# A change to a kernel

A Trainium2 kernel in raw Bass. Each change is traced through the code before it is run; then its result is given, and at the end why.

## The inputs

From the reference program:

~~~python
kernel_name = 'mk_decoder_postln_d1_seqx_r8_cbb2b7'
~~~

The reference program's inputs, by name, type and shape:

~~~text
x: float32 [32, 128, 128]
ctx_1024: float32 [32, 128, 128]
mask_Bx1xSxS2_bk1: bool [32, 1, 128, 128]
L0_attn_w_in: float32 [812, 128]
L0_attn_w_out: float32 [128, 256]
L0_attn_dt_bias: float32 [4]
L0_attn_D: float32 [4]
L0_xattn_Wq: float32 [128, 128]
L0_xattn_bq: float32 [128]
L0_xattn_Wk: float32 [128, 128]
L0_xattn_bk: float32 [128]
L0_xattn_Wv: float32 [128, 128]
L0_xattn_bv: float32 [128]
L0_xattn_Wo: float32 [128, 128]
L0_xattn_bo: float32 [128]
L0_ffn_gate_w: float32 [16, 128]
L0_ffn_gate_bias: float32 [16]
L0_ffn_Wg: float32 [16, 64, 128]
L0_ffn_Wu: float32 [16, 64, 128]
L0_ffn_Wd: float32 [16, 128, 64]
L0_ffn_Ws_g: float32 [128, 128]
L0_ffn_Ws_u: float32 [128, 128]
L0_ffn_Ws_d: float32 [128, 128]
~~~

## The kernel

This version passes the check below. Parts that the changes do not touch are left out, as marked.

~~~python
from contextlib import ExitStack
import concourse.bass as bass
from concourse import mybir
F32 = mybir.dt.float32
F32R = mybir.dt.float32r
BF16 = mybir.dt.bfloat16
U8 = mybir.dt.uint8
ALU = mybir.AluOpType
ACT = mybir.ActivationFunctionType
AX_X = mybir.AxisListType.X
P = 128
NSEQ = 32
# ... lines 13 to 15 left out
D_INNER = 256
HEADS = 4
HD = D_INNER // HEADS
# ... lines 19 to 39 left out
class Sem:
    def __init__(self, ctx, nc, name, n=1, by=1):
        self.sem = ctx.enter_context(nc.semaphore(name))
        self.n, self.by = n, by
    def prime(self, eng):
        eng.sem_inc(self.sem, 2 * self.n * self.by)
    def at(self, g, k=0):
        return (g * self.n + (2 * self.n + k + 1)) * self.by
class DmaSem:
    def __init__(self, ctx, nc, name, dmas=1):
        self.sem = [ctx.enter_context(nc.semaphore(f"{name}{k}")) for k in range(2)]
        self.step = 16 * dmas
    def prime(self, eng):
        for s in self.sem:
            eng.sem_inc(s, self.step)
    def at(self, g, par):
        return g * (self.step // 2) + self.step * (4 - par) // 2
# ... lines 57 to 77 left out
def statistics(dve, g, done, passed, res, stats, mv):
# ... lines 79 to 82 left out
    dve.sem_inc(passed, 1)
# ... lines 84 to 100 left out
def projection_tensors(ctx, nc, t):
    def sb(name, shape, dt=F32):
        return ctx.enter_context(nc.sbuf_tensor(name, shape, dt))
    def sem(name, n=1):
        return Sem(ctx, nc, name, n)
# ... lines 106 to 114 left out
    a.dram = [nc.dram_tensor(n, (2, 2, KEPT, P, 2 * P), BF16, kind="Internal").ap() for n in ("q_scratch", "k_scratch")]
    a.first = sb("q_stack0", [P, 2, XH // 2, 2 * P], BF16), sb("k_stack0", [P, 2, XH // 2, 2 * P], BF16)
    a.ones = ctx.enter_context(nc.semaphore("k_stack0_ones"))
# ... lines 118 to 179 left out
    sp.dma_start(rows[:, 3 * which].rearrange("h p t -> p h t"), part[:, 0, :].rearrange("p (h t) -> p h t", h=2)).then_inc(done, 16)
def stack(sp, a, par, half, which, tile):
    rows = a.dram[which][par, half].rearrange("r (e j c) t -> j r e (c t)", e=XD, j=2)
    again = AGAIN[which]
    for j in range(2):
        for r, src in ((0, rows[j]), (KEPT, rows[j][again:again + NP - KEPT])):
            n = (KEPT, NP - KEPT)[r == KEPT]
            sp.dma_start(tile[64 * j + r * XD:64 * j + (r + n) * XD, half, :, :].rearrange("p c t -> p (c t)"),
                         src.rearrange("r e x -> (r e) x")).then_inc(a.stacked[which][half].sem[par], 16)
def mixer_output(pe, t, g, bank):
    pe.wait_ge(t["y_gated"].sem, t["y_gated"].at(g, 1))
    pe.wait_ge(t["x1_res"].sem, t["x1_res"].at(g - 1, 0))
    for b in range(GS):
        for k in range(2):
            mm = pe.matmul(bank[:, b * P:(b + 1) * P], t["y"][:, k, b * P:(b + 1) * P], t["w_out"][:, k, :],
                           start=(k == 0), stop=(k == 1))
    mm.then_inc(t["out_mm"].sem, 1)
def mixer(nc, t, d, psum, a):
    with ExitStack() as ctx:
        def sb(name, shape, dt=F32):
            return ctx.enter_context(nc.sbuf_tensor(name, shape, dt))
        def sem(name, n=1, by=1):
            return Sem(ctx, nc, name, n, by)
        ident, ident32, norm_c = t["ident"], t["ident32"], t["norm_c"]
        xT = t["x2"]
        w_feat = sb("w_feat", [P, 2, 4, P], F32R)
        w_z = sb("w_z", [P, 2, D_INNER], F32R)
        w_x = sb("w_x", [P, 2, D_INNER], F32R)
        w_dx = sb("w_dx", [P, 2, D_INNER], F32R)
        w_out = t["w_out"]
        upto = sb("upto", [P, P])
        phase = sb("phase", [P, 1])
        soft = sb("soft", [P, NSEQ, 2 * HEADS])
        gate = sb("gate", [P, NSEQ, HEADS])
        ngate = sb("ngate", [P, NSEQ, HEADS])
        shares = sb("shares", [P, 2, NSEQ, HEADS])
        gamma, beta = shares[:, 0], sb("beta", [P, NSEQ, HEADS])
        decay = sb("decay", [P, NSEQ, HEADS])
        alpha = sb("alpha", [P, NSEQ, HEADS])
        upto_s = sb("neg_sums", [P, NSEQ, HEADS])
        sum_rows = sb("sum_rows", [P, P])
        half_dt = sb("half_dt", [P, NSEQ, HEADS])
        th = sb("th", [P, NSEQ, ROT])
        w_loaded, const = sem("w_loaded", 1, 16), sem("const")
        wprep = sem("wprep")
        expo = sb("expo", [P, 2, HEADS, P])
        xhl = sb("xhl", [P, 2, 2, GS, P], F32R)
        prev = sb("prev", [P, 2, D_INNER])
        turns = sb("turns", [P, GS, HEADS, 2, ROT])
        ang, frac = sb("ang", [P, 2, GT]), sb("frac", [P, 2, GT])
        trig = sb("trig", [P, 2, GT])
        whole = trig
        s_hi, s_lo = sem("x_hi"), sem("x_lo")
        s_coef, s_share, s_alpha = (ctx.enter_context(nc.semaphore(n)) for n in ("exponents_pool", "shares_pool", "alpha_ready"))
        s_turns, s_theta, s_ang = sem("turns_ready", 2), sem("theta_mm", 2), sem("ang_ready", 2)
        s_whole, s_frac, s_trig = sem("whole_ready", 2), sem("frac_ready", 2), sem("trig_ready", 2)
        s_feat = sem("feat_mm", 6)
        s_hiz = sem("feat_act", 4)
        s_prod = sem("feat_dve", 8)
        s_row = [sem(f"row_loaded{b}", 1, 16) for b in range(GS)]
        s_sel = sem("row_causal", GS)
        s_sums, s_summed = (ctx.enter_context(nc.semaphore(n)) for n in ("sums_mm", "sums_copied"))
        s_stored = ctx.enter_context(nc.semaphore("rows_stored"))
        pool_passed = ctx.enter_context(nc.semaphore("mixer_pool_passed"))
        rows_dram = nc.dram_tensor("sum_rows_scratch", (NSEQ * HEADS, P), F32, kind="Internal").ap()
        rows = sb("rows", [P, GS, HEADS, P])
        s_xx = sem("x_mm", 2)
        s_g = sem("g_mm", 2 * GS)
        s_exp = sem("expo_ready", GS * HEADS)
        s_xg, s_w = sem("xg_ready", 4), sem("w_ready", 2)
        s_prev = [sem(f"prev_loaded{q}", 1, 16) for q in range(2)]
        sp_passed = ctx.enter_context(nc.semaphore("mixer_sp_passed"))
        s_later = ctx.enter_context(nc.semaphore("later_shares"))
        s_mix = sem("mix_ready", GS)
# ... lines 254 to 259 stand in the diff
        pair = t["pair"]
        HALVES = (slice(0, NSEQ // 2), slice(NSEQ // 2, NSEQ))
        def angles(act, g):
            for k in range(2):
                act.wait_ge(s_theta.sem, s_theta.at(g, k))
                act.wait_ge(s_frac.sem, s_frac.at(g - 1, k))
                act.activation(ang[:, k, :], (P0, P1)[k][:, :], ACT.Identity, bias=phase[:, 0:1]).then_inc(s_ang.sem, 1)
        def sines(act, g):
            for k in range(2):
                act.wait_ge(s_frac.sem, s_frac.at(g, k))
                act.wait_ge(s_prod.sem, s_prod.at(g - 1, 3))
                act.activation(trig[:, k, :], frac[:, k, :], ACT.Sin, scale=TWO_PI).then_inc(s_trig.sem, 1)
        def split_hi(act, g, par):
            act.wait_ge(s_y.sem, s_y.at(g - 2, 3))
            act.sem_inc(act_passed, 1)
            act.activation(xhl[:, par, 0], xT[:, bass.ds(g * GS, GS), :], ACT.Copy).then_inc(s_hi.sem, 1)
        def steps_of(pool, g):
            pool.wait_ge(s_theta.sem, s_theta.at(g - 1, 1))
            for cs in range(2):
                pool.tensor_tensor(turns[:, :, :, cs, :],
                                   bc(th[:, bass.ds(g * GS, GS), None, :], [P, GS, HEADS, ROT]),
                                   bc(half_dt[:, bass.ds(g * GS, GS), :, None], [P, GS, HEADS, ROT]),
                                   ALU.mult).then_inc(s_turns.sem, 1)
        def fractions(dve, g):
            dve.wait_ge(s_ang.sem, s_ang.at(g, 1))
            dve.wait_ge(s_prod.sem, s_prod.at(g - 1, 3))
            dve.tensor_scalar(whole[:, :, :], ang[:, :, :], ROUND, -ROUND, ALU.add, ALU.add).then_inc(s_whole.sem, 2)
            dve.wait_ge(s_whole.sem, s_whole.at(g, 1))
            dve.wait_ge(s_trig.sem, s_trig.at(g - 1, 1))
            dve.tensor_tensor(frac[:, :, :], ang[:, :, :], whole[:, :, :], ALU.subtract).then_inc(s_frac.sem, 2)
        def split_lo(dve, g, par):
            dve.wait_ge(s_hi.sem, s_hi.at(g))
            dve.tensor_tensor(xhl[:, par, 1], xT[:, bass.ds(g * GS, GS), :], xhl[:, par, 0].bitcast(F32),
                              ALU.subtract)\
                .then_inc(s_lo.sem, 1)
        def theta(pe, g):
            pe.wait_ge(s_turns.sem, s_turns.at(g, 1))
            for k in range(2):
                pe.wait_ge(s_prod.sem, s_prod.at(g - 1, 6 + k))
                for b in range(GS):
                    mm = pe.matmul((P0, P1)[k][:, b * P:(b + 1) * P],
                                   turns[:, b, 2 * k:2 * k + 2, :, :].rearrange("p h c r -> p (h c r)"),
                                   upto[:, :], start=True, stop=True)
                mm.then_inc(s_theta.sem, 1)
        def features(pe, g, par, cs):
            pe.wait_ge(s_lo.sem, s_lo.at(g))
            freed = [(s_ang, 0), (s_ang, 1), (s_prod, 1), (s_prod, 3), (s_prod, 4), (s_prod, 5)]
            for c in cs:
                bank = (P0, P1)[c % 2]
                pe.wait_ge(freed[c][0].sem, freed[c][0].at(g, freed[c][1]))
                m = (P, P, PLAIN, PLAIN, P, P)[c]
                w = w_feat[:, :, c, 0:m] if c < 4 else w_z[:, :, (c - 4) * P:(c - 3) * P]
                for n, (i, v) in enumerate(((0, 0), (0, 1), (1, 0))):
                    mm = pe.matmul(bank[0:m, :], w[:, i, :], xhl[:, par, v], start=(n == 0), stop=(n == 2))
                mm.then_inc(s_feat.sem, 1)
        def exponents(pool, half):
            dec = decay[:, HALVES[half], :]
            pool.tensor_tensor(dec, dec, soft[:, HALVES[half], 0:4], ALU.mult).then_inc(s_coef, 1)
        def coefficients(pool, half):
            seqs, dt = HALVES[half], soft[:, HALVES[half], 0:4]
            pool.tensor_tensor(gamma[:, seqs, :], gate[:, seqs, :], dt, ALU.mult).then_inc(s_share, 1)
            pool.wait_ge(s_share, 3 * half + 1)
            pool.tensor_tensor(ngate[:, seqs, :], dt, gamma[:, seqs, :], ALU.subtract).then_inc(s_share, 1)
        def sums(pe, half, bank):
            dec = decay[:, HALVES[half], :].rearrange("p b h -> p (b h)")
            pe.wait_ge(s_coef, half + 1)
            pe.matmul(bank[64 * half:64 * half + 64, 0:P], dec, upto[:, :], start=True, stop=True)
            pe.matmul(bank[:, P:P + 64], upto[:, :], dec, start=True, stop=True).then_inc(s_sums, 1)
        def sums_out(act, half, bank):
            rows_of = slice(64 * half, 64 * half + 64)
            act.wait_ge(s_sums, half + 1)
            act.activation(sum_rows[rows_of, :], bank[rows_of, 0:P], ACT.Copy).then_inc(s_summed, 1)
            act.activation(upto_s[:, HALVES[half], :].rearrange("p b h -> p (b h)"), bank[:, P:P + 64], ACT.Copy, scale=-1.0)\
                .then_inc(s_summed, 1)
        def store_sums(sp, half):
            rows_of = slice(64 * half, 64 * half + 64)
            sp.wait_ge(s_summed, 2 * half + 1)
            sp.dma_start(rows_dram[rows_of, :], sum_rows[rows_of, :]).then_inc(s_stored, 16)
        def load_row(sp, g, b):
            sp.wait_ge(s_exp.sem, s_exp.at(g - 1, HEADS * b + HEADS - 1))
            sp.dma_start(rows[:, b, :, :], rows_dram[bass.ds((g * GS + b) * HEADS, HEADS), :]
                         .rearrange("h t -> (h t)").partition_broadcast(P).rearrange("p (h t) -> p h t", h=HEADS))\
                .then_inc(s_row[b].sem, 16)
        def causal(pool, g, b):
            pool.wait_ge(s_row[b].sem, s_row[b].at(g))
            pool.sem_inc(pool_passed, 1)
            pool.affine_select(out=rows[:, b, :, :], in_=rows[:, b, :, :], compare_op=ALU.is_ge, fill=NEG, base=0,
                               pattern=[[0, HEADS], [1, P]], channel_multiplier=-1).then_inc(s_sel.sem, 1)
        def expos(act, g, b):
            act.wait_ge(s_sel.sem, s_sel.at(g, b))
            act.wait_ge(s_mix.sem, s_mix.at(g, b - 2))
            for h in range(HEADS):
                act.activation(expo[:, b % 2, h, :], rows[:, b, h, :], ACT.Exp,
                               bias=upto_s[:, bass.ds(g * GS + b, 1), h]).then_inc(s_exp.sem, 1)
        def alphas(act, half):
            act.wait_ge(s_coef, half + 1)
            act.activation(alpha[:, HALVES[half], :], decay[:, HALVES[half], :], ACT.Exp).then_inc(s_alpha, 1)
        def betas(pool, half):
            seqs = HALVES[half]
            pool.wait_ge(s_alpha, half + 1)
            pool.wait_ge(s_share, 3 * half + 2)
            pool.tensor_tensor(beta[:, seqs, :], ngate[:, seqs, :], alpha[:, seqs, :], ALU.mult).then_inc(s_share, 1)
        with ExitStack() as c1:
            w_in = c1.enter_context(nc.sbuf_tensor("w_in", [P, O_S + SMALL], F32))
            w_dx32 = c1.enter_context(nc.sbuf_tensor("w_dx32", [P, D_INNER], F32))
            dt_bias = c1.enter_context(nc.sbuf_tensor("dt_bias", [P, 2 * HEADS], F32))
            d_skip = c1.enter_context(nc.sbuf_tensor("d_skip", [P, HEADS], F32))
            scratch = c1.enter_context(nc.sbuf_tensor("scratch", [P, P], F32))
            small = c1.enter_context(nc.sbuf_tensor("small", [P, NSEQ, SMALL], F32))
            e8 = c1.enter_context(nc.sbuf_tensor("e8", [P, NSEQ, 2 * HEADS], F32))
            s8 = c1.enter_context(nc.sbuf_tensor("s8", [P, NSEQ, 2 * HEADS], F32))
            q8 = c1.enter_context(nc.sbuf_tensor("q8", [P, NSEQ, 2 * HEADS], F32))
            p8 = c1.enter_context(nc.sbuf_tensor("p8", [P, NSEQ, 2 * HEADS], F32))
            wqk = c1.enter_context(nc.sbuf_tensor("wqk", [P, 2, P], F32))
            s_att = c1.enter_context(nc.semaphore("att_weights"))
            BIASED, DONE = (18, 36), (35, 53)
            s_xt = [c1.enter_context(nc.semaphore(f"xt_loaded{g}")) for g in range(NG)]
            s_mm = c1.enter_context(nc.semaphore("small_mm"))
            s_ev = c1.enter_context(nc.semaphore("small_copied"))
            s_act = c1.enter_context(nc.semaphore("small_act"))
            s_dve = c1.enter_context(nc.semaphore("small_dve"))
            s_pool = c1.enter_context(nc.semaphore("mixer_consts"))
            s_wl = c1.enter_context(nc.semaphore("mixer_weights"))
            s_win = c1.enter_context(nc.semaphore("w_in_loaded"))
            block = c1.enter_context(nc.Block())
            @block.sync
            def _(sp):
                sp.dma_start(w_in[:, :], d["w_inT"]).then_inc(s_win, 16)
                for g in range(NG):
                    sp.dma_start(xT[:, g * GS:(g + 1) * GS, :], d["xT"][:, g * GT:(g + 1) * GT]
                                 .rearrange("p (b t) -> p b t", t=P)).then_inc(s_xt[g], 16)
                for dst, src in ((wqk[:, 0, :], d["Wq"]), (wqk[:, 1, :], d["Wk"]), (t["w_v"][:, :], d["Wv"]), (t["w_o"][:, :], d["Wo"]),
                                 (a.bqk[:, 0:1], d["bq"].rearrange("(p o) -> p o", o=1)),
                                 (a.bqk[:, 1:2], d["bk"].rearrange("(p o) -> p o", o=1)),
                                 (t["b_v"][:, :], d["bv"].partition_broadcast(P)), (t["b_o"][:, :], d["bo"].partition_broadcast(P))):
                    sp.dma_start(dst, src).then_inc(s_att, 16)
# ... lines 396 to 401 stand in the diff
                    load_row(sp, 0, b)
                store_sums(sp, 1)
                sp.wait_ge(s_att, 9 * 16)
            @block.gpsimd
            def _(pool):
                for s in (s_sel, s_turns, s_w):
                    s.prime(pool)
                pool.dma_start(dt_bias[:, 0:HEADS], d["dt_bias"].partition_broadcast(P)).then_inc(s_wl, 16)
                pool.dma_start(d_skip[:, :], d["D"].partition_broadcast(P)).then_inc(s_wl, 16)
                pool.dma_start(w_out[:, :, :], d["w_outT"].rearrange("(c k) n -> k c n", k=P)).then_inc(s_wl, 16)
                pool.memset(scratch[:, :], 1.0).then_inc(s_pool, 1)
                pool.wait_ge(s_pool, 1)
                pool.affine_select(out=upto[:, :], in_=scratch[:, :], compare_op=ALU.is_ge, fill=0.0, base=0,
                                   pattern=[[1, P]], channel_multiplier=-1).then_inc(s_pool, 1)
                pool.affine_select(out=ident[:, :], in_=scratch[:, :], compare_op=ALU.is_equal, fill=0.0, base=0,
                                   pattern=[[1, P]], channel_multiplier=-1).then_inc(s_pool, 1)
                pool.affine_select(out=ident32[:, :], in_=scratch[:, :], compare_op=ALU.is_equal, fill=0.0, base=0,
                                   pattern=[[1, P]], channel_multiplier=-1).then_inc(s_pool, 1)
                for k, value in enumerate((LN_EPS, -0.5)):
                    pool.memset(norm_c[:, k, :], value).then_inc(s_pool, 1)
                pool.memset(a.neg_i[:, :], 0.0).then_inc(s_pool, 1)
                pool.wait_ge(s_pool, 7)
                pool.affine_select(out=a.neg_i[:, :], in_=a.neg_i[:, :], compare_op=ALU.not_equal, fill=MASKED, base=0,
                                   pattern=[[1, P]], channel_multiplier=-1)
                pool.wait_ge(s_dve, DONE[0])
                exponents(pool, 0)
                steps_of(pool, 0)
                coefficients(pool, 0)
                betas(pool, 0)
                pool.wait_ge(s_dve, DONE[1])
                exponents(pool, 1)
            @block.tensor
            def _(pe):
                for s in (s_theta, s_feat, s_xx, s_g, s_y, s_o):
                    s.prime(pe)
                pe.wait_ge(s_win, 16)
                for g in range(NG):
                    pe.wait_ge(s_xt[g], 16)
                    if g >= 2:
                        pe.wait_ge(s_ev, g - 1)
                    for b in range(GS):
                        mm = pe.matmul(psum[g % 2][:, b * SMALL:(b + 1) * SMALL], xT[:, g * GS + b, :],
                                       w_in[:, O_S:], start=True, stop=True)
                    mm.then_inc(s_mm, 1)
                pe.wait_ge(s_ev, NG)
                pe.wait_ge(s_pool, 2)
                sums(pe, 0, PX0)
                theta(pe, 0)
                features(pe, 0, 0, (0, 1))
                sums(pe, 1, PX1)
            @block.scalar
            def _(act):
                for s in (s_hi, s_hiz, s_exp, s_ang, s_trig):
                    s.prime(act)
                act.wait_ge(s_xt[0], 16)
                split_hi(act, 0, 0)
                for half, seqs in enumerate(HALVES):
                    for g in range(half * NG // 2, (half + 1) * NG // 2):
                        act.wait_ge(s_mm, g + 1)
                        act.activation(small[:, g * GS:(g + 1) * GS, :], psum[g % 2][:, 0:GS * SMALL], ACT.Copy).then_inc(s_ev, 1)
                    act.wait_ge(s_ev, (half + 1) * NG // 2)
                    act.activation(th[:, seqs, :], small[:, seqs, 12:SMALL], ACT.Tanh).then_inc(s_act, 1)
                    act.activation(ngate[:, seqs, :], small[:, seqs, 8:12], ACT.Exp, scale=-1.0).then_inc(s_act, 1)
                    act.wait_ge(s_dve, BIASED[half])
                    act.activation(e8[:, seqs, :], soft[:, seqs, :], ACT.Abs).then_inc(s_act, 1)
                    act.wait_ge(s_act, 4 * half + 3)
                    act.activation(e8[:, seqs, :], e8[:, seqs, :], ACT.Exp, scale=-1.0).then_inc(s_act, 1)
                sums_out(act, 0, PX0)
                alphas(act, 0)
                angles(act, 0)
                sines(act, 0)
                sums_out(act, 1, PX1)
            @block.vector
            def _(dve):
                steps = [0]
                def link(ins):
                    steps[0] += 1
                    ins.then_inc(s_dve, 1)
# ... lines 480 to 486 stand in the diff
                    dve.memset(phase[64 * h + 32:64 * h + 64, :], 0.0)
                link(dve.memset(dt_bias[:, HEADS:], 0.0))
                split_lo(dve, 0, 0)
                dve.wait_ge(s_win, 16)
                dve.wait_ge(s_wl, 48)
                link(dve.tensor_tensor(w_dx32[:, :].rearrange("p (h e) -> p h e", h=HEADS),
                                       w_in[:, O_X:O_X + D_INNER].rearrange("p (h e) -> p h e", h=HEADS),
                                       bc(d_skip[:, :, None], [P, HEADS, HD]), ALU.mult))
                parts = [(w_feat[:, :, c, :].rearrange("p v (h r) -> p v h r", h=4), bc(w_in[:, None, o:o + ROT], [P, 4, ROT]))
                         for c, o in ((0, O_B), (1, O_C))]
                parts += [(w_feat[:, :, c, 0:PLAIN], w_in[:, o + ROT:o + P]) for c, o in ((2, O_B), (3, O_C))]
                parts += [(w_z[:, :, :], w_in[:, O_Z:O_Z + D_INNER]), (w_x[:, :, :], w_in[:, O_X:O_X + D_INNER]),
                          (w_dx[:, :, :], w_dx32[:, :])]
                for w, src in parts:
                    dve.tensor_copy(w[:, 0], src).then_inc(s_dve, 1)
                steps[0] += len(parts)
                dve.wait_ge(s_dve, steps[0])
                for w, src in parts:
                    dve.tensor_tensor(w[:, 1], src, w[:, 0].bitcast(F32), ALU.subtract).then_inc(s_dve, 1)
                steps[0] += len(parts)
                dve.wait_ge(s_att, 9 * 16)
                link(dve.tensor_copy(a.wqk_hl[:, :, 0, :], wqk[:, :, :]))
                dve.tensor_tensor(a.wqk_hl[:, :, 1, :], wqk[:, :, :], a.wqk_hl[:, :, 0, :].bitcast(F32), ALU.subtract)
                for half, seqs in enumerate(HALVES):
                    u, e, s, q, p = (x[:, seqs, :] for x in (soft, e8, s8, q8, p8))
                    dve.wait_ge(s_ev, (half + 1) * NG // 2)
                    link(dve.tensor_tensor(u, small[:, seqs, 0:8], bc(dt_bias[:, None, :], [P, NSEQ // 2, 8]), ALU.add))
                    assert steps[0] == BIASED[half], steps
                    dve.wait_ge(s_act, 4 * half + 2)
                    link(dve.tensor_scalar(gate[:, seqs, :], ngate[:, seqs, :], 1.0, None, ALU.add))
                    link(dve.reciprocal(gate[:, seqs, :], gate[:, seqs, :]))
                    dve.wait_ge(s_act, 4 * half + 4)
                    link(dve.tensor_scalar(s, e, 2.0, None, ALU.add))
                    link(dve.reciprocal(q, s))
                    link(dve.tensor_tensor(s, e, q, ALU.mult))
                    link(dve.tensor_tensor(p, s, s, ALU.mult))
                    link(dve.tensor_scalar(q, p, 1.0 / 13, None, ALU.mult))
                    for k in range(5, 0, -1):
                        link(dve.scalar_tensor_tensor(q, q, 1.0 / (2 * k + 1), p, ALU.add, ALU.mult))
                    link(dve.scalar_tensor_tensor(q, q, 1.0, s, ALU.add, ALU.mult))
                    link(dve.tensor_scalar(p, u, 0.0, None, ALU.max))
                    link(dve.scalar_tensor_tensor(u, q, 2.0, p, ALU.mult, ALU.add))
                    link(dve.tensor_scalar(half_dt[:, seqs, :], soft[:, seqs, 0:4], 0.5, None, ALU.mult))
                    link(dve.tensor_scalar(decay[:, seqs, :], soft[:, seqs, 4:8], -1.0, -A_FLOOR, ALU.mult, ALU.min))
                    assert steps[0] == DONE[half], steps
                fractions(dve, 0)
        xres = sb("xres0", [P, GS, P]), t["xres1"]
        b_rot = sb("b_rot", [P, 2, 2, GT])
        plain = sb("plain", [PLAIN, 2, 2, 2, GT], F32R)
        tz = sb("tz", [P, 2, 2, GT])
        mix = sb("mix", [P, 2, HEADS, P])
        w_tok = sb("w_tok", [P, GS, D_INNER])
        xnext = sb("xnext", [P, 2, D_INNER])
        y = t["y"]
        res, stats, mv, rstd = t["res"], t["stats"], t["mv"], t["rstd"]
        x1 = t["x1"]
        s_res, s_x1 = t["x1_res"], t["x1_out"]
        block = ctx.enter_context(nc.Block())
        @block.sync
        def _(sp):
            for s in (s_x, a.d_c, a.d_mask, *a.stored, *a.stacked[0], *a.stacked[1]):
                s.prime(sp)
            a.d_c.prime(sp)
            for g in range(2):
                sp.dma_start(a.mask8[:, g, :].bitcast(mybir.dt.int32), d["mask"][:, g * GT:(g + 1) * GT])\
                    .then_inc(a.d_mask.sem[g], 16)
# ... lines 553 to 565 stand in the diff
                    .then_inc(s_x.sem[par], 16)
                if left:
                    load_row(sp, g + 1, 0)
                load_prev(g, 1)
                if left:
                    for b in range(1, GS):
                        load_row(sp, g + 1, b)
                    load_prev(g + 1, 0)
                if not left:
                    store_parts(sp, a, 0, 0, 1)
                    sp.wait_ge(a.ones, 1)
                    sp.wait_ge(a.stored[1].sem[0], a.stored[1].at(0, 0))
                    stack(sp, a, 0, 0, 1, a.first[1])
                    store_parts(sp, a, 0, 0, 0)
                    stack(sp, a, 0, 1, 1, a.first[1])
                    sp.wait_ge(a.stored[0].sem[0], a.stored[0].at(0, 0))
                    stack(sp, a, 0, 0, 0, a.first[0])
            load_prev(0, 0)
            pairs(sp, group)
        @block.scalar
        def _(act):
            for s in (a.a_c, a.a_x, *a.act):
                s.prime(act)
            def plain_hi(g, par):
                for k in range(2):
                    act.wait_ge(s_feat.sem, s_feat.at(g, 2 + k))
                    act.wait_ge(s_g.sem, s_g.at(g - 2, 2 * GS - 1))
                    act.activation(plain[:, par, k, 0, :], (P0, P1)[k][0:PLAIN, :], ACT.Copy).then_inc(s_hiz.sem, 1)
            def gates(g):
                for k in range(2):
                    act.wait_ge(s_feat.sem, s_feat.at(g, 4 + k))
                    act.wait_ge(s_yg.sem, s_yg.at(g - 1, k))
                    act.activation(tz[:, 0, k, :], (P0, P1)[k][:, :], ACT.Tanh, scale=0.5).then_inc(s_hiz.sem, 1)
            def group(g, par, left):
                if left:
                    split_hi(act, g + 1, 1 - par)
                for b in range(GS):
                    if b < GS - 1:
                        expos(act, g, b + 1)
                    elif left:
                        expos(act, g + 1, 0)
                    if left and b == 0:
                        angles(act, g + 1)
                    if not left and b == 0:
                        x1T_hi(act, a, 0, P0)
                        part_first(act, a, 0, 0, 1, P1)
                    if not left and b == 1:
                        part_second(act, a, 0, 1)
                        context_hi(act, a, 1, 1)
                        part_first(act, a, 0, 0, 0, P0)
                    if not left and b == 2:
                        part_second(act, a, 0, 0)
                        part_first(act, a, 1, 1, 1, P1)
                    if not left and b == 3:
                        x1T_hi(act, a, 1, P0)
                        part_second(act, a, 1, 1)
                    if left and b == 1:
                        sines(act, g + 1)
                    if left and b == 2:
                        plain_hi(g + 1, 1 - par)
                if left:
                    gates(g + 1)
                if left == 1:
                    context_hi(act, a, 0, 0)
            alphas(act, 1)
            plain_hi(0, 0)
            gates(0)
            expos(act, 0, 0)
            pairs(act, group)
        @block.gpsimd
        def _(pool):
            for s in (s_x1, *a.third):
                s.prime(pool)
            def inputs_of(g, q):
                pool.wait_ge(s_xg.sem, s_xg.at(g, 2 * q + 1))
                pool.wait_ge(s_prev[q].sem, s_prev[q].at(g))
                w = w_tok[:, 2 * q:2 * q + 2, :]
                pool.tensor_tensor(w, w, prev[:, :, :], ALU.add).then_inc(s_w.sem, 1)
            def normalise(g):
                normalise_pool(pool, g, s_res, s_x1, res, mv, rstd, norm_c, x1[:, bass.ds(g * GS, GS), :])
            def group(g, par, left):
                if left == 2:
                    steps_of(pool, g + 2)
                if not left:
                    part_third(pool, a, 0, 1)
                if left:
                    causal(pool, g + 1, 0)
                inputs_of(g, 1)
                if left:
                    for b in range(1, GS):
                        causal(pool, g + 1, b)
                else:
                    part_third(pool, a, 0, 0)
                if left:
                    if left == 1:
                        pool.memset(a.first[1][:, :, :].bitcast(F32), TWO_ONES).then_inc(a.ones, 1)
                    inputs_of(g + 1, 0)
                    if left == 2:
                        pool.wait_ge(s_frac.sem, s_frac.at(g + 2, 1))
                        normalise(g)
                if not left:
                    normalise(g - 1)
                    part_third(pool, a, 1, 1)
            coefficients(pool, 1)
            betas(pool, 1)
            for b in range(2):
                causal(pool, 0, b)
            steps_of(pool, 1)
            for b in range(2, GS):
                causal(pool, 0, b)
            inputs_of(0, 0)
            pairs(pool, group)
        @block.vector
        def _(dve):
            for s in (s_res, a.v_c, a.v_x, *a.dve):
                s.prime(dve)
            def rotate(g, par):
                dve.wait_ge(s_g.sem, s_g.at(g - 2, 2 * GS - 1))
                dve.wait_ge(s_feat.sem, s_feat.at(g, 0))
                dve.wait_ge(s_trig.sem, s_trig.at(g, 1))
                dve.tensor_tensor(b_rot[:, par, :, :], bc(P0[:, None, :], [P, 2, GT]), trig[:, :, :], ALU.mult).then_inc(s_prod.sem, 2)
                dve.wait_ge(s_feat.sem, s_feat.at(g, 1))
                dve.tensor_tensor(c_rot[:, par, :, :], bc(P1[:, None, :], [P, 2, GT]), trig[:, :, :], ALU.mult).then_inc(s_prod.sem, 2)
            def plain_lo(g, par):
                for k in range(2):
                    dve.wait_ge(s_hiz.sem, s_hiz.at(g, k))
                    dve.tensor_tensor(plain[:, par, k, 1, :], (P0, P1)[k][0:PLAIN, :], plain[:, par, k, 0, :].bitcast(F32),
                                      ALU.subtract).then_inc(s_prod.sem, 1)
            def gates(g):
                for k in range(2):
                    dve.wait_ge(s_hiz.sem, s_hiz.at(g, 2 + k))
                    dve.wait_ge(s_yg.sem, s_yg.at(g - 1, k))
                    dve.scalar_tensor_tensor(tz[:, 1, k, :], tz[:, 0, k, :], 1.0, (P0, P1)[k][:, :], ALU.add, ALU.mult)\
# ... lines 699 to 705 stand in the diff
                    dve.tensor_tensor(dst.rearrange("p b (h e) -> p (b h) e", h=HEADS),
                                      (PX0, PX1)[q][:, :].rearrange("p (b h e) -> p (b h) e", b=2, h=HEADS),
                                      bc(shares[:, s, bass.ds(g * GS + 2 * q, 2), :].rearrange("p b h -> p (b h)")[:, :, None],
                                         [P, 2 * HEADS, HD]), ALU.mult).then_inc(s_xg.sem, 1)
            def group(g, par, left):
                if left:
                    split_lo(dve, g + 1, 1 - par)
                for b in range(GS):
                    if b == 1:
                        inputs_of(g, 1)
                    dve.wait_ge(s_g.sem, s_g.at(g, 2 * b + 1))
                    dve.wait_ge(s_exp.sem, s_exp.at(g, HEADS * b + HEADS - 1))
                    dve.wait_ge(s_y.sem, s_y.at(g, b - 2))
                    dve.tensor_tensor(mix[:, b % 2, :, :].rearrange("p (k j) t -> p j k t", j=2),
                                      pair[:, :, 0:2 * P].rearrange("p j (k t) -> p j k t", k=2),
                                      expo[:, b % 2, :, :].rearrange("p (k j) t -> p j k t", j=2), ALU.mult).then_inc(s_mix.sem, 1)
                    if left and b == 0:
                        fractions(dve, g + 1)
                    if not left and b == 0:
                        x1T_lo(dve, a, 0, P0)
                        part_rest(dve, a, 0, 1, P1)
                    if not left and b == 1:
                        context_lo(dve, a, 1, 1)
                        part_rest(dve, a, 0, 0, P0)
                    if not left and b == 3:
                        part_rest(dve, a, 1, 1, P1)
                    if left and b == 1:
                        rotate(g + 1, 1 - par)
                    if left and b == 2:
                        plain_lo(g + 1, 1 - par)
                dve.wait_ge(s_y.sem, s_y.at(g, 3))
                dve.wait_ge(s_o.sem, s_o.at(g - 1))
                dve.wait_ge(s_prod.sem, s_prod.at(g, 7))
                for k in range(2):
                    dve.scalar_tensor_tensor(y[:, k, :], tz[:, 1, k, :], 0.5, (PY0, PY1)[k][:, :], ALU.mult, ALU.mult)\
                        .then_inc(s_yg.sem, 1)
                if not left:
                    x1T_lo(dve, a, 1, P0)
                    dve.wait_ge(s_o.sem, s_o.at(g))
                    dve.wait_ge(s_x.sem[par], s_x.at(g, par))
                    residual_sum(dve, g, PY1, xres[par][:, :, :], s_x1, s_res, res)
                if left:
                    gates(g + 1)
                    inputs_of(g + 1, 0)
                    if left == 1:
                        context_lo(dve, a, 0, 0)
                    dve.wait_ge(s_o.sem, s_o.at(g))
                    dve.wait_ge(s_x.sem[par], s_x.at(g, par))
                    residual_dve(dve, g, PX1, xres[par][:, :, :], s_x1, s_res, dve_passed, res, stats, mv)
            rotate(0, 0)
            plain_lo(0, 0)
            gates(0)
            dve.wait_ge(s_later, 16)
            inputs_of(0, 0)
            pairs(dve, group)
        @block.tensor
        def _(pe):
            for s in (a.p_x, a.p_v, *a.mm):
                s.prime(pe)
            def tokens(g, par, q):
                bank = (PX0, PX1)[q]
                pe.wait_ge(s_xg.sem, s_xg.at(g - 1, 2 * q + 1))
                if q == 1:
                    pe.wait_ge(s_res.sem, s_res.at(g - 1, 0))
                for b in range(2):
                    for n, (a, v) in enumerate(((0, 0), (0, 1), (1, 0))):
                        mm = pe.matmul(bank[:, b * D_INNER:(b + 1) * D_INNER], xhl[:, par, a, 2 * q + b, :],
                                       w_x[:, v, :], start=(n == 0), stop=(n == 2))
# ... lines 774 to 797 left out
            def back(g, b):
                pe.wait_ge(s_mix.sem, s_mix.at(g, b))
                pe.wait_ge(s_w.sem, s_w.at(g, b // 2))
# ... lines 801 to 846 left out
def attention(nc, t, d, psum, a, e):
# ... lines 848 to 850 left out
    with ExitStack() as ctx:
        def sb(name, shape, dt=F32):
            return ctx.enter_context(nc.sbuf_tensor(name, shape, dt))
        def sem(name, n=1, by=1):
            return Sem(ctx, nc, name, n, by)
        def raw(name):
            return ctx.enter_context(nc.semaphore(name))
# ... lines 858 to 880 left out
        m_dram = nc.dram_tensor("max_scratch", (2, 2, 48, 2 * P), BF16, kind="Internal").ap()
# ... lines 882 to 893 left out
        sp_passed, act_passed, dve_passed, pe_passed = raw("att_sp_passed"), raw("att_act_passed"), raw("att_dve_passed"), raw("att_pe_passed")
# ... lines 895 to 901 left out
        def _(sp):
# ... lines 903 to 908 left out
            def stacks(g, par, half):
                sp.wait_ge(a.stored[1].sem[par], a.stored[1].at(g, par))
                sp.sem_inc(sp_passed, 1)
# ... lines 912 to 933 left out
        def _(pool):
# ... lines 935 to 937 left out
            def masks(g, par, bs):
                pool.wait_ge(d_mask.sem[par], d_mask.at(g, par))
                for b in bs:
                    pool.wait_ge(p_t.sem, p_t.at(g - 2, 4 * b + 3))
                    pool.sem_inc(pool_passed, 1)
# ... lines 943 to 1001 left out
        def _(act):
# ... lines 1003 to 1010 left out
            def store_max(g, par, half):
# ... lines 1012 to 1016 left out
                act.sem_inc(act_passed, 1)
# ... lines 1018 to 1190 left out
        def _(pe):
# ... lines 1192 to 1210 left out
            def masked(banks, par, b, kind):
                for ver in range(2):
                    for j in range(2):
                        rows, half = slice(64 * j, 64 * j + 64), (j + ver) % 2
                        pe.matmul(banks[j][:, :].rearrange("p (i h k) -> p i h k", i=4, h=2)[:, :, half, :],
                                  mask[rows, par, b, kind + ver, :], bc(neg_i[rows, None, 64 * j:64 * j + 64], [64, 4, 64]),
# ... lines 1217 to 1270 left out
            def max_rows(g, half, freed):
                pe.wait_ge(v_split.sem, v_split.at(g, 4 * half + 3))
                pe.wait_ge(*freed)
                pe.sem_inc(pe_passed, 1)
# ... lines 1275 to 1351 left out
def expert_tensors(ctx, nc, t, psum, a):
    def sb(name, shape, dt=F32):
        return ctx.enter_context(nc.sbuf_tensor(name, shape, dt))
    def sem(name, n=1):
        return Sem(ctx, nc, name, n)
# ... lines 1357 to 1360 left out
    e.cw_dram = nc.dram_tensor("cw_scratch", (2, EXPERTS, GT), F32, kind="Internal").ap()
# ... lines 1362 to 1366 left out
    e.before = sb("before", [P, 4, 4])
# ... lines 1368 to 1379 left out
    e.loaded, e.steps, e.dve_passed = (ctx.enter_context(nc.semaphore(n)) for n in
# ... lines 1381 to 1387 left out
    before, steps = e.before, e.steps
# ... lines 1389 to 1392 left out
def load_weights(pool, d, e):
    for k, (name, shared) in enumerate((("WgT", "Ws_gT"), ("WuT", "Ws_uT"))):
        pool.dma_start(e.w_raw[:, k, 0, :], d[shared]).then_inc(e.loaded, 16)
        pool.dma_start(e.w_raw[:, k, 1:, :], d[name].rearrange("p (c n) -> p c n", n=P)).then_inc(e.loaded, 16)
    pool.dma_start(e.w_down[:, 0, :], d["Ws_dT"]).then_inc(e.loaded, 16)
    pool.dma_start(e.w_down[:, 1:, :], d["WdT"].rearrange("(c p) n -> p c n", p=P)).then_inc(e.loaded, 16)
    pool.dma_start(e.wg_raw[:, :], d["gate_wT"]).then_inc(e.loaded, 16)
    pool.dma_start(e.bias[:, :], d["gate_bias"].partition_broadcast(P)).then_inc(e.loaded, 16)
def split_weights(pool, e):
    w_raw, w_up, steps = e.w_raw, e.w_up, e.steps
    pool.wait_ge(e.loaded, 8 * 16)
# ... lines 1404 to 1462 left out
def select_experts(dve, e, g):
# ... lines 1464 to 1470 left out
    dve.sem_inc(e.dve_passed, 1)
# ... lines 1472 to 1475 left out
    dve.sem_inc(e.dve_passed, 1)
# ... lines 1477 to 1505 left out
def experts(nc, t, d, out, psum, e):
    with ExitStack() as ctx:
        def sb(name, shape, dt=F32):
            return ctx.enter_context(nc.sbuf_tensor(name, shape, dt))
        def sem(name, n=1, by=1):
            return Sem(ctx, nc, name, n, by)
        def raw(name):
            return ctx.enter_context(nc.semaphore(name))
# ... lines 1514 to 1533 left out
        def _(sp):
            d_x.prime(sp)
            sp.sem_inc(d_x.sem[0], 16)
            d_out.prime(sp)
            for loaded in d_share:
                loaded.prime(sp)
            def load_shares(g, par):
                sp.wait_ge(e.d_stored.sem, e.d_stored.at(g))
                by_half = e.cw_dram[par].rearrange("(c j) t -> j c t", j=2)
                for q, loaded in enumerate(d_share):
                    sp.wait_ge(v_hid.sem, v_hid.at(g - 1, 2 * q + 1))
                    for j in range(2):
                        sp.dma_start(share[EI * j:EI * j + EI, 2 * q:2 * q + 2, :],
                                     by_half[j, 2 * q:2 * q + 2].partition_broadcast(EI)).then_inc(loaded.sem, 16)
# ... lines 1548 to 1739 left out
def kernel(**inputs):
# ... lines 1741 to 1744 left out
    d = {k: nc.dram_tensor(k + "_in", a.shape, mybir.dt.from_np(a.dtype), kind="ExternalInput").ap() for k, a in arrays.items()}
    out = nc.dram_tensor("out", (NSEQ * P, P), F32, kind="ExternalOutput").ap()
# ... lines 1747 to 1749 left out
~~~

## The check

Each version is built for the chip and then run in the instruction-level simulator with its race detector on. The run must end, and the outputs must be finite and agree with the reference within bounds. A version can fail by a data race, a semaphore race, a deadlock, NaN or inf, wrong values, a read of memory that it has not written, or a refusal by the build. The simulator fills memory that was never written with NaN and refuses most reads of bytes that still belong to an earlier tile.

## Change 1, to the kernel above

~~~diff
--- before.py
+++ after.py
@@ -254,6 +254,9 @@
         s_y = sem("y_mm", GS)
         s_yg, s_o, s_x = t["y_gated"], t["out_mm"], t["x_in"]
         c_rot = sb("c_rot", [P, 2, 2, GT])
+        s_zero = ctx.enter_context(nc.semaphore("zero_row"))
+        s_moved = [sem(f"moved_stored{q}", 1, 16) for q in range(2)]
+        moved_dram = nc.dram_tensor("moved_scratch", (P + 1, 2, D_INNER), F32, kind="Internal").ap()
         act_passed = ctx.enter_context(nc.semaphore("mixer_act_passed"))
         dve_passed = ctx.enter_context(nc.semaphore("mixer_dve_passed"))
         P0, P1, PX0, PX1, GA, GB, PY0, PY1 = psum
@@ -396,6 +399,8 @@
                 sp.dma_start(a.cin[:, :, :], d["ctxT"][:, 0:2 * GT].rearrange("p (g t) -> p g t", t=GT)).then_inc(s_att, 16)
                 for b in range(GS):
                     s_row[b].prime(sp)
+                sp.wait_ge(s_zero, 1)
+                sp.dma_start(moved_dram[0:1], prev[0:1, :, :]).then_inc(s_zero, 16)
                 store_sums(sp, 0)
                 sp.wait_ge(s_stored, 16)
                 for b in range(GS):
@@ -480,7 +485,7 @@
                     dve.wait_ge(s_dve, steps[0])
                 for s in (s_lo, s_prod, s_xg, s_mix, s_yg, s_whole, s_frac):
                     s.prime(dve)
-                dve.memset(prev[0:1, :, :], 0.0)
+                dve.memset(prev[0:1, :, :], 0.0).then_inc(s_zero, 1)
                 dve.memset(shares[:, 1], 0.0)
                 for h in range(2):
                     dve.memset(phase[64 * h:64 * h + 32, :], 0.25)
@@ -553,13 +558,16 @@
             sp.wait_ge(s_share, 6)
             sp.dma_start(shares[0:P - 1, 1], beta[1:P]).then_inc(s_later, 16)
             sp.wait_ge(s_stored, 32)
-            for loaded in s_prev:
+            for loaded in (*s_prev, *s_moved):
                 loaded.prime(sp)
+            sp.wait_ge(s_zero, 17)
             def load_prev(g, q):
                 sp.wait_ge(s_xg.sem, s_xg.at(g, 2 * q))
+                sp.dma_start(moved_dram[1:P + 1], xnext[:, :, :]).then_inc(s_moved[q].sem, 16)
+                sp.wait_ge(s_moved[q].sem, s_moved[q].at(g))
                 sp.sem_inc(sp_passed, 1)
                 sp.wait_ge(s_w.sem, s_w.at(g, q - 1))
-                sp.dma_start(prev[1:P, :, :], xnext[0:P - 1, :, :]).then_inc(s_prev[q].sem, 16)
+                sp.dma_start(prev[:, :, :], moved_dram[0:P]).then_inc(s_prev[q].sem, 16)
             def group(g, par, left):
                 sp.wait_ge(s_res.sem, s_res.at(g - 2, 0))
                 sp.dma_start(xres[par][:, :, :], d["x"].rearrange("(b t) d -> t b d", t=P)[:, bass.ds(g * GS, GS), :])\
@@ -699,7 +707,7 @@
                         .then_inc(s_prod.sem, 1)
             def inputs_of(g, q):
                 dve.wait_ge(s_xx.sem, s_xx.at(g, q))
-                dve.wait_ge(s_prev[1 - q].sem, s_prev[1 - q].at(g - 1 + q))
+                dve.wait_ge(s_moved[1 - q].sem, s_moved[1 - q].at(g - 1 + q))
                 for s, dst in ((1, xnext[:, :, :]), (0, w_tok[:, 2 * q:2 * q + 2, :])):
                     if s == 0:
                         dve.wait_ge(s_y.sem, s_y.at(g - 1, 2 * q + 1))
~~~

### Trace

1. Hunks, in order.
 - 254: adds semaphore `s_zero`, two `s_moved` (n=1, by=16), and one DRAM scratch `moved_dram` (129, 2, 256) F32.
 - 396: SP waits `s_zero` >= 1, then copies `prev[0:1]` to `moved_dram[0:1]`, +16 on `s_zero`.
 - 480: the DVE memset of `prev[0:1]` now increments `s_zero` by 1.
 - 553: primes `s_moved`; waits `s_zero` >= 17; `load_prev` stores `xnext` to `moved_dram[1:129]`, waits for it, then loads `prev[:]` from `moved_dram[0:128]`.
 - 699: DVE's `inputs_of` waits `s_moved[1 - q]` instead of `s_prev[1 - q]`.

2. Is the semaphore arithmetic of `s_zero` sound? The memset gives 1. SP's DMA is issued only after `sp.wait_ge(s_zero, 1)`, so only the memset can meet that wait. The DMA adds 16, total 17, and `sp.wait_ge(s_zero, 17)` asks for all of it. The Trainium skill's DMA page advises a dedicated semaphore that is 0 at first DMA use, and this one holds 1. The stated hazard there is partial counts satisfying a wait, and 17 is reached only with all sixteen increments. No partial count passes, though the style departs from the advice.

3. Can that early wait deadlock? The memset follows only the primes and the lines just before them in the DVE stream, before `split_lo(dve, 0, 0)`. It needs nothing that SP does after its wait. SP's later `store_sums(sp, 0)` is merely delayed. No cycle appears.

4. Values of `s_moved`. `prime` adds 2·1·16 = 32. `at(g)` = (g + 3)·16. Trip g=0, q=0: the store brings `s_moved[0]` to 48 = at(0), and SP waits 48. DVE `inputs_of(0, 0)` waits `s_moved[1].at(-1)` = 32, the prime. `inputs_of(0, 1)` waits `s_moved[0].at(0)` = 48. `inputs_of(1, 0)` waits `s_moved[1].at(0)` = 48. With `load_prev` called once per (g, q), trip g=5 gives 128 and the pattern holds to the last group. Only one store per semaphore is in flight, because SP waits for it at once.

5. Bytes and contents. `moved_dram[0]` is the zero row; rows 1 to 128 are `xnext` partitions 0 to 127. The load takes rows 0 to 127, so `prev[p] = xnext[p-1]` and `prev[0] = 0`, as before. Every loaded row has been written: row 0 by the 17 wait, the rest by the `s_moved[q].at(g)` wait. Both DMAs go between SBUF and DRAM with partitions in dim 0, so the operands are legal. `prev[0:1]` is now rewritten by each load; its early read has completed by the 17 wait. SBUF does not grow.

6. Is `xnext` protected? DVE overwrites it in `inputs_of` after `dve.wait_ge(s_moved[1 - q].sem, ...)`, which covers the only reader of `xnext`, the store. That closes. Is `prev` protected? The load stands after `sp.wait_ge(s_w.sem, s_w.at(g, q - 1))`, as the old copy did, so Pool's earlier read is done.

7. Now the new buffer: `moved_dram` is single, used by both q. Before a store into rows 1 to 128, has the preceding load out of rows 0 to 127 finished? SP issue order does not answer this; the DMA page says two DMAs on the same engine or queue are not ordered without waiting on the first one's semaphore. The load's completion is signalled by `s_prev[q]`, and the change takes DVE's wait on `s_prev` away.

8. Pair A: load (g-1, 1), then store (g, 0). The store follows `s_xg.at(g, 0)`, from DVE's `inputs_of(g, 0)`. For g >= 1 that call follows `dve.wait_ge(s_y.sem, s_y.at(g, 3))` of the previous group, so it follows back(g-1, 3). `back` waits `s_w.at(g-1, 1)`, and Pool increments that only after `pool.wait_ge(s_prev[1].sem, s_prev[1].at(g-1))`. The load is therefore complete before the store; this pair is ordered.

9. Pair B: load (g, 0), then store (g, 1). SP issues the load, then in `group(g)` the x load, `load_row(g+1, 0)`, then `load_prev(g, 1)`. The store's guard is `s_xg.at(g, 2)`. For g=0: `s_xg.at(0, 2)` comes from DVE's `inputs_of(0, 1)`, run at b=1 before mix(0, 1). Its waits up to the `xnext` product are `s_xx.at(0, 1)` and `s_moved[0].at(0)` = 48. The latter says the first store landed, and says nothing of the first load.

10. Could something earlier on DVE carry it? mix(0, 0) waits `s_g.at(0, 1)`, `s_exp.at(0, 3)` and `s_y.at(0, -2)`; the last is a prime. `s_exp` comes from `expos`, which waits `s_sel` and `s_mix.at(0, -2)`. Pool issues `causal(0, 0..3)` before `inputs_of(0, 0)`, so `s_sel` does not imply `s_prev[0]`. `fractions(dve, 1)` waits `s_ang.at(1, 1)`, from theta(1), whose `s_turns` comes from `steps_of(pool, 1)`, also ahead of `inputs_of(0, 0)`. On SP, `load_row(1, 0)` waits `s_exp.at(0, 3)`, and `s_res.at(g - 2, 0)` is older still. None names `s_prev[0].at(0)`.

11. The one remaining carrier is PE: if back(g, 0), which waits `s_w.at(g, 0)`, stands before tokens(g, 1) or theta(g+1) in the PE stream, then `s_xx` or `s_ang` would imply the load. Those lines (774 to 797, 801 to 846) are left out. `tokens` itself waits only `s_xg.at(g - 1, 2q + 1)` and `s_res.at(g - 1, 0)`, so its printed waits allow it before back(g, 0).

12. Middle trip, g=5, is the same: mix(5, 0) waits `s_y` of group 4, and `inputs_of(5, 1)` waits `s_moved[0].at(5)` = 128. The `s_w.at(g, 0)` wait that would prove load (g, 0) done does stand in `load_prev(g, 1)`, but after the new store: `sp.dma_start(moved_dram[1:P + 1], ...)` precedes `sp.wait_ge(s_w.sem, s_w.at(g, q - 1))`. In the old code that wait stood before the only DMA. The new store can therefore start while load (g, 0) is still reading rows 1 to 127.

13. Weighing. Values, counts, initialisation and progress hold. The printed lines leave store (g, 1) into `moved_dram` unordered with load (g, 0) out of it: the scratch has one slot, DVE no longer waits `s_prev`, and the `s_w` wait follows the store. Only an unseen PE order could close it. The forecast is a data race on DRAM, met first in group 0; the data would probably still be right.

Verdict before the run: it fails with a data race (chance of passing: 29 in 100).

### Result

The version failed with a data race.

~~~text
RaceCondition: Single-core race (core 0)
WRITE(moved_scratch) without proper synchronization with prior op READ(moved_scratch) that updates prev_loaded0 to 48, but this WRITE only waited on prev_loaded0 >= 0. Both are SDMA packets (numbered per (queue, engine) ring, over the whole run, in the order their producers registered them): prior is packets on HWDGE queue of SP (qSPDynamicHW) engines 0,1,2,3,4,5,6,7,8,9,10,11,12,13,14,15 (#29 on engine 0); current is packets on HWDGE queue of SP (qSPDynamicHW) engines 0,1,2,3,4,5,6,7,8,9,10,11,12,13,14,15 (#32 on engine 0): the two DMAs spray these bytes over their engines differently (or the [cut]
Prior Instruction I-447 :  SP DMACopy wait:S[w_ready]>=4 out=[dt.float32@prev_set:[[512, 128], [1, 512]]] in=[dt.float32@moved_scratch_set:[[512, 128], [1, 512]]] queue=qSPDynamicHW mode=Copy oob_is_err=True cce_op=AluOpType.bypass single_packet=False ant_dge_precooked=True  update:S[prev_loaded0]+=16
Current Instruction I-488 :  SP DMACopy wait:S[xg_ready]>=R[SP_tmp_485] out=[dt.float32@moved_scratch_set+512:[[512, 128], [1, 512]]] in=[dt.float32@xnext_set:[[512, 128], [1, 512]]] queue=qSPDynamicHW mode=Copy oob_is_err=True cce_op=AluOpType.bypass single_packet=False ant_dge_precooked=True  update:S[moved_stored1]+=16
~~~

## Trying a fix

Step 12 found this, from step 9's Pair B: prior I-447 is load (0, 0), which brings `prev_loaded0` to 48, and current I-488 is store (0, 1) into `moved_scratch`, waiting only on `xg_ready`. The `s_w` wait belongs before the store.

~~~diff
--- before.py
+++ after.py
@@ -564,8 +564,8 @@
             def load_prev(g, q):
                 sp.wait_ge(s_xg.sem, s_xg.at(g, 2 * q))
+                sp.sem_inc(sp_passed, 1)
+                sp.wait_ge(s_w.sem, s_w.at(g, q - 1))
                 sp.dma_start(moved_dram[1:P + 1], xnext[:, :, :]).then_inc(s_moved[q].sem, 16)
                 sp.wait_ge(s_moved[q].sem, s_moved[q].at(g))
-                sp.sem_inc(sp_passed, 1)
-                sp.wait_ge(s_w.sem, s_w.at(g, q - 1))
                 sp.dma_start(prev[:, :, :], moved_dram[0:P]).then_inc(s_prev[q].sem, 16)
             def group(g, par, left):
~~~

`s_w.at(g, q - 1)` follows Pool's wait for the preceding load, for both values of q, so each store finds the scratch free. The load stays behind the same wait. DVE now depends on `s_w` through `s_moved`, as it did through `s_prev` in the passing kernel, so no new cycle appears. Counts and space stay the same. What remains is a hidden second fault in the later groups, which seems unlikely. Chance of passing: 92 in 100.

The patched version stopped with an error in the simulator.

~~~text
RuntimeError: Attempt to update semaphore #195 out_ready but it's being used by a software dma
~~~

### A second try, on top of the first

The first try's cause was right: no race on `moved_scratch` is reported. A fault that the race hid now shows: `out_ready` is updated on semaphore #195, which the simulator counts as a software DMA's. Change 1 allocates three more semaphores, `s_zero` and two `s_moved`, ahead of the `c1` ones, so numbers shift. Pool's three DMAs on `s_wl` are software DMAs, and `s_wl` is released with `c1`; likely #195 was its number and `out_ready` received it. The repair must restore the passing kernel's numbering, so the three go. `s_prev[q]` takes n=2: prime 64, store to `at(g, 0)` = 80 and load to `at(g, 1)` = 96 at g=0. `s_later` counts memset 1, zero row 17, shares 33.

~~~diff
--- before.py
+++ after.py
@@ -248,5 +248,5 @@
         s_exp = sem("expo_ready", GS * HEADS)
         s_xg, s_w = sem("xg_ready", 4), sem("w_ready", 2)
-        s_prev = [sem(f"prev_loaded{q}", 1, 16) for q in range(2)]
+        s_prev = [sem(f"prev_loaded{q}", 2, 16) for q in range(2)]
         sp_passed = ctx.enter_context(nc.semaphore("mixer_sp_passed"))
         s_later = ctx.enter_context(nc.semaphore("later_shares"))
@@ -255,6 +255,4 @@
         s_yg, s_o, s_x = t["y_gated"], t["out_mm"], t["x_in"]
         c_rot = sb("c_rot", [P, 2, 2, GT])
-        s_zero = ctx.enter_context(nc.semaphore("zero_row"))
-        s_moved = [sem(f"moved_stored{q}", 1, 16) for q in range(2)]
         moved_dram = nc.dram_tensor("moved_scratch", (P + 1, 2, D_INNER), F32, kind="Internal").ap()
         act_passed = ctx.enter_context(nc.semaphore("mixer_act_passed"))
@@ -400,6 +398,6 @@
                 for b in range(GS):
                     s_row[b].prime(sp)
-                sp.wait_ge(s_zero, 1)
-                sp.dma_start(moved_dram[0:1], prev[0:1, :, :]).then_inc(s_zero, 16)
+                sp.wait_ge(s_later, 1)
+                sp.dma_start(moved_dram[0:1], prev[0:1, :, :]).then_inc(s_later, 16)
                 store_sums(sp, 0)
                 sp.wait_ge(s_stored, 16)
@@ -486,5 +484,5 @@
                 for s in (s_lo, s_prod, s_xg, s_mix, s_yg, s_whole, s_frac):
                     s.prime(dve)
-                dve.memset(prev[0:1, :, :], 0.0).then_inc(s_zero, 1)
+                dve.memset(prev[0:1, :, :], 0.0).then_inc(s_later, 1)
                 dve.memset(shares[:, 1], 0.0)
                 for h in range(2):
@@ -556,16 +554,16 @@
                 sp.dma_start(a.mask8[:, g, :].bitcast(mybir.dt.int32), d["mask"][:, g * GT:(g + 1) * GT])\
                     .then_inc(a.d_mask.sem[g], 16)
+            sp.wait_ge(s_later, 17)
             sp.wait_ge(s_share, 6)
             sp.dma_start(shares[0:P - 1, 1], beta[1:P]).then_inc(s_later, 16)
             sp.wait_ge(s_stored, 32)
-            for loaded in (*s_prev, *s_moved):
+            for loaded in s_prev:
                 loaded.prime(sp)
-            sp.wait_ge(s_zero, 17)
             def load_prev(g, q):
                 sp.wait_ge(s_xg.sem, s_xg.at(g, 2 * q))
                 sp.sem_inc(sp_passed, 1)
                 sp.wait_ge(s_w.sem, s_w.at(g, q - 1))
-                sp.dma_start(moved_dram[1:P + 1], xnext[:, :, :]).then_inc(s_moved[q].sem, 16)
-                sp.wait_ge(s_moved[q].sem, s_moved[q].at(g))
+                sp.dma_start(moved_dram[1:P + 1], xnext[:, :, :]).then_inc(s_prev[q].sem, 16)
+                sp.wait_ge(s_prev[q].sem, s_prev[q].at(g, 0))
                 sp.dma_start(prev[:, :, :], moved_dram[0:P]).then_inc(s_prev[q].sem, 16)
             def group(g, par, left):
@@ -647,5 +645,5 @@
             def inputs_of(g, q):
                 pool.wait_ge(s_xg.sem, s_xg.at(g, 2 * q + 1))
-                pool.wait_ge(s_prev[q].sem, s_prev[q].at(g))
+                pool.wait_ge(s_prev[q].sem, s_prev[q].at(g, 1))
                 w = w_tok[:, 2 * q:2 * q + 2, :]
                 pool.tensor_tensor(w, w, prev[:, :, :], ALU.add).then_inc(s_w.sem, 1)
@@ -708,5 +706,5 @@
             def inputs_of(g, q):
                 dve.wait_ge(s_xx.sem, s_xx.at(g, q))
-                dve.wait_ge(s_moved[1 - q].sem, s_moved[1 - q].at(g - 1 + q))
+                dve.wait_ge(s_prev[1 - q].sem, s_prev[1 - q].at(g - 1 + q, 0))
                 for s, dst in ((1, xnext[:, :, :]), (0, w_tok[:, 2 * q:2 * q + 2, :])):
                     if s == 0:
@@ -764,5 +762,5 @@
             plain_lo(0, 0)
             gates(0)
-            dve.wait_ge(s_later, 16)
+            dve.wait_ge(s_later, 33)
             inputs_of(0, 0)
             pairs(dve, group)
~~~

The number and order of semaphores are again those of the passing kernel, so `out_ready` should get its old number. The new risk is in the shared counts. SP waits for each store before it issues the load on the same semaphore, for the preceding load through `s_w` before each store, and for 17 before the shares copy, so no partial count can pass a wait. A left-out wait on `s_prev` or `s_later` would break this, which is unlikely. Chance of passing: 88 in 100.

The patched version passed the check.

The last run bears out both the order and the counts; the patched version was not run on a chip. The patch cures the race, and the refusal is gone with it. That `s_wl` held #195 is a guess at left-out lines. No message shows that a chip would go wrong with the shifted numbers, so for the refusal the last patch is only known to satisfy the simulator. "The repair must restore the passing kernel's numbering" is too strong: keeping every semaphore off a number used before would do. Given up are `s_zero`, `s_moved` and the store's overlap with Pool's preceding add; a slot per q is another place to mend.

## Why change 1 failed

The deciding rule is on the Trainium skill's DMA page: nothing orders DMAs across the 16 engines, only the completion semaphore does. The passing kernel had no scratch: its one DMA stood behind the `s_w` wait, and DVE waited `s_prev` before rewriting `xnext`.

Within one ring a later packet's write does come after an earlier packet's read, so the race lies between rings. Rows shift by one partition between load and store, so by the descriptor swizzle row 4 is loaded by engine 1 and stored by engine 0. A chip could therefore read overwritten rows; not run there.

The second run showed another rule: the simulator refuses an engine's own update of a semaphore that it still counts as a software DMA's.

The trace in hindsight. Steps 7, 9 and 12 decided it, and they hold. The race came in group 0, as step 13 forecast.

Step 11 left open whether the unprinted PE order places back(g, 0) first; the result settles that no credited wait chain reached the store. Step 8's ordering also leans partly on left-out `back` lines; the message names only the other pair. Step 13's remark that the data would probably be right was not tested by any run.

The trace checked the values of the new semaphores, but not what adding three of them does to the numbers of the others. The race hid that fault until the first patch.

To carry over. When a copy is split into a store to and a load from a single DRAM scratch, check that each next store waits, directly or through other engines, for the previous load's completion where the two can use different rings, and that the wait proving it stands before the store rather than only before the next load. Check also whether an added semaphore can shift another onto a number that a software DMA has used.
